# A change to a kernel

A Trainium2 kernel in Tile for eight cores. Each change is traced through the code before it is run; then its result is given, and at the end why.

## The inputs

From the reference program:

~~~python
kernel_name = 'mk_prb_d1_jaxref_r4_7a048c'
~~~

The reference program's inputs, by name, type and shape, before any split over the cores:

~~~text
L0_attn_x: bfloat16 [16, 512, 256]
L0_attn_w_down_q: bfloat16 [128, 256]
L0_attn_w_down_kv: bfloat16 [128, 256]
L0_attn_w_up_q: bfloat16 [1024, 128]
L0_attn_w_up_k: bfloat16 [1024, 128]
L0_attn_w_up_v: bfloat16 [1024, 128]
L0_attn_w_out: bfloat16 [256, 1024]
L0_attn_ln_scale: bfloat16 [256]
L0_attn_ln_bias: bfloat16 [256]
L0_ffn_centroids: bfloat16 [8, 256]
L0_ffn_ln_g: bfloat16 [256]
L0_ffn_ln_b: bfloat16 [256]
L0_ffn_w1: bfloat16 [8, 256, 1024]
L0_ffn_b1: bfloat16 [8, 1024]
L0_ffn_w2: bfloat16 [8, 1024, 256]
L0_ffn_b2: bfloat16 [8, 256]
~~~

## The kernel

This version passes the check below.

~~~python
from contextlib import nullcontext
import numpy as np
from statistics import NormalDist
import concourse.bass as bass
import concourse.tile as tile
from concourse import mybir
from concourse.kernels.custom_comms.mesh import tile_mesh_allgather_device
AF = mybir.ActivationFunctionType
ALU = mybir.AluOpType
AX = mybir.AxisListType
F32 = mybir.dt.float32
F16 = mybir.dt.float16
BF = mybir.dt.bfloat16
I32 = mybir.dt.int32
EPS = 1e-5
GROUPS = [list(range(8))]
SHARD = ("core_a", "core_b", "hbm")
T, E, C = 8192, 8, 1024
OFF = 14
STEPS = 2
FFN_AT = 9
OP0_AT = 14
def input_shard_spec():
    return {
        "L0_attn_x": (SHARD, None, None),
        "L0_ffn_w1": (SHARD, None, None),
        "L0_ffn_b1": (SHARD, None),
        "L0_ffn_w2": (SHARD, None, None),
        "L0_ffn_b2": (SHARD, None),
    }
def _consts():
    f = 1.0 / 10000.0 ** (np.arange(0, 64, 2, dtype=np.float32) / 64)
    f = np.concatenate([f, f])[::2]
    col = np.arange(512)
    ang = np.outer(f, ((col % 128) * 4 + col // 128).astype(np.float32))
    cos = np.concatenate([np.cos(ang)] * 4, 0).astype(np.float16)
    s = np.sin(ang)
    sin = np.concatenate([-s, s, -s, s], 0).astype(np.float16)
    nd = NormalDist()
    cf = np.zeros((128, 64), np.float32)
    for e in range(7):
        q = 1 / (8 - e)
        z = nd.inv_cdf(1 - q)
        cf[:, e] = z
        cf[:, 8 + e] = 1 / ((T - C * e) * nd.pdf(z))
        cf[:, 16 + e] = OFF * cf[:, 8 + e]
    for e in range(8):
        cf[:, 24 + e] = C * e - 1
    p = np.arange(128)
    for i in range(8):
        cf[:, 32 + i] = p * 8 + i
    cf[:, 40] = 8 * p
    iota = np.zeros((8, 128), np.float16)
    for i in range(8):
        iota[i] = p * 8 + i
    iota = np.broadcast_to(iota.reshape(1, 1024), (128, 1024)).astype(np.float16)
    tri = np.triu(np.ones((128, 128), np.float32), 1)
    ident = np.eye(128, dtype=np.float32)
    ones = np.ones((128, 128), np.float32)
    f32c = np.concatenate([cf, ident, tri, ones], 1)
    sel = np.zeros((128, 2, 128), np.float16)
    for j in range(2):
        sel[j, j] = 1
        sel[64 + j, j] = 1
    f16c = np.concatenate([cos, sin, iota, ident.astype(np.float16), sel.reshape(128, 256)], 1).astype(np.float16)
    return f32c, f16c
def kernel(tc: tile.TileContext, ins: dict, outs: list) -> None:
    nc = tc.nc
    V, S, PE, G = nc.vector, nc.scalar, nc.tensor, nc.gpsimd
    out = outs[0]
    f32c, f16c = _consts()
    d_f32 = nc.inline_tensor(f32c, name="cf32")
    d_f16 = nc.inline_tensor(f16c, name="cf16")
    fall = nc.dram_tensor("fall", [T, 256], BF)
    pid = nc.partition_id()
    hall = nc.dram_tensor("hall", [T, 256], F16)
    with tc.sbuf_pool(name="k", bufs=1) as kp, tc.sbuf_pool(name="w", bufs=2) as wp, \
            tc.sbuf_pool(name="st", bufs=3) as st, tc.psum_pool(name="ps", bufs=1) as pp:
        def ex_tile():
            return pp.tile([128, 2, 512], F32, name="ex", tag="ex", bufs=3)
        def mx_tile(dt=F32, n=512):
            if dt == F32:
                return pp.tile([128, 512], F32, name="mx", tag="av", bufs=1)[:, 0:n]
            return pp.tile([128, 2, 1024], dt, name="mx", tag="ex", bufs=3)[:, 0, 0:n]
        def rt_tile(n, dt=F32):
            return pp.tile([128, n], dt, name="rt", tag="rt", bufs=1)
        xt = kp.tile([128, 8, 256], BF, name="xt")
        xin = ins["L0_attn_x"].rearrange("b (p q) d -> b p q d", q=4)
        nc.sync.dma_start(out=xt[:, 0:4, :], in_=xin[0])
        nc.scalar.dma_start(out=xt[:, 4:8, :], in_=xin[1])
        rows = kp.tile([32, 128], BF, name="rows")
        def row_load(r0_, r1_, nm, pat):
            nc.sync.dma_start(out=rows[r0_:r1_, :], in_=ins["L0_" + nm].rearrange(pat, p=128))
        cf = kp.tile([128, 448], F32, name="cf")
        nc.sync.dma_start(out=cf[:], in_=d_f32[:, :])
        ch = kp.tile([128, 2048 + 128 + 256], F16, name="ch")
        row_load(0, 2, "attn_ln_scale", "(c p) -> c p")
        row_load(2, 4, "attn_ln_bias", "(c p) -> c p")
        row_load(4, 6, "ffn_ln_g", "(c p) -> c p")
        row_load(6, 8, "ffn_ln_b", "(c p) -> c p")
        row_load(8, 16, "ffn_b1", "o (c p) -> (o c) p")
        row_load(16, 32, "ffn_centroids", "e (c p) -> (e c) p")
        nc.scalar.dma_start(out=ch[:], in_=d_f16[:, :])
        wnat = kp.tile([128, 2, 256], BF, name="wnat")
        nc.sync.dma_start(out=wnat[:, 0, :], in_=ins["L0_attn_w_down_q"][:, :])
        nc.sync.dma_start(out=wnat[:, 1, :], in_=ins["L0_attn_w_down_kv"][:, :])
        early = kp.tile([128, 8192], BF, name="early", tag="big")
        unat = early[:, 0:3072].rearrange("p (k a j) -> p k a j", k=3, a=8)
        onat = early[:, 3072:5120].rearrange("p (a j) -> p a j", a=2)
        xT = early[:, 5120:7168].rearrange("p (c t) -> p c t", c=2)
        for k, n in enumerate(("q", "k", "v")):
            nc.sync.dma_start(out=unat[:, k], in_=ins["L0_attn_w_up_" + n].rearrange("(a p) j -> p a j", p=128))
        nc.sync.dma_start(out=onat, in_=ins["L0_attn_w_out"].rearrange("(a p) j -> p a j", p=128))
        w1 = kp.tile([128, 2, 1024], BF, name="w1")
        w2 = kp.tile([128, 8, 256], BF, name="w2")
        b2 = kp.tile([128, 256], BF, name="b2")
        def ffn_loads():
            nc.sync.dma_start(out=w1[:], in_=ins["L0_ffn_w1"].rearrange("o (c p) f -> p (o c) f", p=128))
            nc.sync.dma_start(out=w2[:], in_=ins["L0_ffn_w2"].rearrange("o (c p) f -> p (o c) f", p=128))
            nc.sync.dma_start(out=b2[:], in_=ins["L0_ffn_b2"][:, :].to_broadcast([128, 256]))
        zc, invc, tgc, ebc, iotar, pcol = (cf[:, 0:7], cf[:, 8:15], cf[:, 16:23], cf[:, 24:32], cf[:, 32:40], cf[:, 40:41])
        ident32, tri, ones32 = cf[:, 64:192], cf[:, 192:320], cf[:, 320:448]
        cosT, sinT, iota16 = ch[:, 0:512], ch[:, 512:1024], ch[:, 1024:2048]
        ident16 = ch[:, 2048:2176]
        sel16 = ch[:, 2176:2432].rearrange("p (j m) -> p j m", j=2)
        identb = kp.tile([128, 128], BF, name="identb")
        V.tensor_copy(out=identb[:], in_=ident32)
        onesb = kp.tile([128, 128], BF, name="onesb")
        V.memset(onesb[:], 1.0)
        avgb = kp.tile([128, 128], BF, name="avgb")
        G.memset(avgb[:], 1.0 / 128.0)
        warm = kp.tile([128, 1], F32, name="warm")
        V.memset(warm[:], 1.0)
        S.activation(out=warm[:], in_=warm[:], func=AF.Sqrt)
        mv = kp.tile([128, 8, 2], F32, name="mv")
        rr = kp.tile([128, 2, 8], F32, name="rr")
        hat = kp.tile([128, 8, 256], F16, name="hat", tag="hat")
        hT = kp.tile([128, 2, 1024], F16, name="hT")
        pc = kp.tile([128, 32], F32, name="pc")
        mcol = mv[:, :, 0:1].rearrange("p i o -> p (i o)")
        r0 = rr[:, 0, :]
        r1 = rr[:, 1, :]
        def norm_tokens(b):
            ts = slice(4 * b, 4 * b + 4)
            for i in range(4 * b, 4 * b + 4):
                bs = st.tile([128, 6], F32, name="bs")
                V.bn_stats(out=bs[:], in_=xt[:, i, :])
                V.bn_aggr(out=mv[:, i, :], in_=bs[:])
            vcol = mv[:, ts, 1:2].rearrange("p i o -> p (i o)")
            V.tensor_scalar(out=rr[:, 0, ts], in0=vcol, scalar1=1.0 + EPS, scalar2=EPS * EPS, op0=ALU.mult, op1=ALU.add)
            V.tensor_scalar(out=rr[:, 1, ts], in0=vcol, scalar1=EPS, scalar2=None, op0=ALU.add)
            S.activation(out=rr[:, :, ts], in_=rr[:, :, ts], func=AF.Sqrt)
            V.reciprocal(rr[:, :, ts], rr[:, :, ts])
            for i in range(4 * b, 4 * b + 4):
                V.tensor_scalar(out=hat[:, i, :], in0=xt[:, i, :], scalar1=mv[:, i, 0:1], scalar2=r0[:, i:i + 1], op0=ALU.subtract, op1=ALU.mult)
        def norm_transposes(b):
            tp = pp.tile([128, 2, 1024], F16, name="mx", tag="ex", bufs=3)
            for c in range(2):
                for i in range(4):
                    PE.transpose(tp[:, c, i * 128:(i + 1) * 128], hat[:, 4 * b + i, c * 128:(c + 1) * 128], ident16)
                dst = hT[:, c, b * 512:(b + 1) * 512]
                if c == 0:
                    S.activation(out=dst, in_=tp[:, c, 0:512], func=AF.Identity, scale=pc[:, c:c + 1], bias=pc[:, 2 + c:3 + c])
                else:
                    V.tensor_scalar(out=dst, in0=tp[:, c, 0:512], scalar1=pc[:, c:c + 1], scalar2=pc[:, 2 + c:3 + c], op0=ALU.mult, op1=ALU.add)
        norm_tokens(0)
        pc_ps = rt_tile(32, BF)
        PE.transpose(pc_ps[:], rows[:], identb[0:32, 0:32])
        V.tensor_copy(out=pc[:], in_=pc_ps[:])
        wdT = kp.tile([128, 2, 2, 128], BF, name="wdT")
        tp = mx_tile(BF, 512)
        for k in range(2):
            for c in range(2):
                PE.transpose(tp[:, (2 * k + c) * 128:(2 * k + c + 1) * 128], wnat[:, k, c * 128:(c + 1) * 128], identb[:])
        S.copy(out=wdT[:].rearrange("p a b c -> p (a b c)"), in_=tp[:])
        norm_transposes(0)
        wuT = kp.tile([128, 3, 1024], BF, name="wuT")
        def wu_unit(k):
            tp = mx_tile(BF, 1024)
            for a in range(8):
                PE.transpose(tp[:, a * 128:(a + 1) * 128], unat[:, k, a, :], identb[:])
            if k == 2:
                S.copy(out=wuT[:, k, :], in_=tp[:])
                return
            for eo in range(2):
                dst = wuT[:, k, :].rearrange("p (h o f) -> p o h f", o=2, f=32)[:, eo]
                src = tp[:].rearrange("p (h f o) -> p o h f", o=2, f=32)[:, eo]
                if k == 0:
                    S.activation(out=dst, in_=src, func=AF.Copy, scale=0.125)
                else:
                    V.tensor_copy(out=dst, in_=src)
        wu_unit(0)
        wu_unit(1)
        every = kp.tile([128, 8, 80], F32, name="every")
        def scores():
            gc = kp.tile([128, 2, 8], F32, name="gc")
            for c in range(2):
                V.tensor_scalar(out=gc[:, c, :], in0=pc[:, 16:32].rearrange("p (e c) -> p c e", c=2)[:, c, :],
                                scalar1=pc[:, 4 + c:5 + c], scalar2=None, op0=ALU.mult)
            gb = kp.tile([128, 2, 16], BF, name="gb")
            V.tensor_copy(out=gb[:, :, 0:8], in_=gc[:])
            V.tensor_tensor(out=gb[:, :, 8:16], in0=gc[:], in1=gb[:, :, 0:8], op=ALU.subtract)
            for c in range(2):
                tp = mx_tile(BF, 1024)
                for i in range(8):
                    PE.transpose(tp[:, i * 128:(i + 1) * 128], xt[:, i, c * 128:(c + 1) * 128], identb[:])
                S.copy(out=xT[:, c, :], in_=tp[:])
            sc = rt_tile(144)
            for i in range(8):
                for c in range(2):
                    PE.matmul(sc[:, i * 16:(i + 1) * 16], lhsT=xT[:, c, i * 128:(i + 1) * 128], rhs=gb[:, c, :], start=(c == 0), stop=(c == 1))
            for c in range(2):
                PE.matmul(sc[:, 128:144], lhsT=onesb[:], rhs=gb[:, c, :], start=(c == 0), stop=(c == 1))
            scs = kp.tile([128, 9, 2, 8], F32, name="scs")
            V.tensor_copy(out=scs[:].rearrange("p i h e -> p (i h e)"), in_=sc[:])
            sx = kp.tile([128, 9, 8], F32, name="sx")
            V.tensor_tensor(out=sx[:], in0=scs[:, :, 0, :], in1=scs[:, :, 1, :], op=ALU.add)
            own80 = kp.tile([128, 80], F32, name="own")
            own = own80[:, 0:64].rearrange("p (e i) -> p e i", e=8)
            tmp = kp.tile([128, 8, 8], F32, name="tmp")
            V.tensor_tensor(out=tmp[:], in0=mcol.unsqueeze(1).to_broadcast([128, 8, 8]), in1=sx[:, 8, :].unsqueeze(2).to_broadcast([128, 8, 8]), op=ALU.mult)
            V.tensor_tensor(out=tmp[:], in0=sx[:, 0:8, :].rearrange("p i e -> p e i"), in1=tmp[:], op=ALU.subtract)
            V.tensor_tensor(out=own, in0=tmp[:], in1=r0.unsqueeze(1).to_broadcast([128, 8, 8]), op=ALU.mult)
            V.tensor_tensor(out=tmp[:], in0=own, in1=own, op=ALU.mult)
            V.tensor_reduce(out=own80[:, 64:72], in_=own, axis=AX.X, op=ALU.add)
            V.tensor_reduce(out=own80[:, 72:80], in_=tmp[:], axis=AX.X, op=ALU.add)
            lp = rt_tile(16)
            PE.matmul(lp[:], lhsT=ones32, rhs=own80[:, 64:80], start=True, stop=True)
            ms = kp.tile([128, 16], F32, name="ms")
            V.tensor_scalar(out=ms[:], in0=lp[:], scalar1=1.0 / C, scalar2=None, op0=ALU.mult)
            V.tensor_scalar(out=own80[:, 64:72], in0=ms[:, 0:8], scalar1=1.0 / 8, scalar2=None, op0=ALU.mult)
            V.tensor_tensor(out=ms[:, 0:8], in0=ms[:, 0:8], in1=ms[:, 0:8], op=ALU.mult)
            V.tensor_tensor(out=ms[:, 8:16], in0=ms[:, 8:16], in1=ms[:, 0:8], op=ALU.subtract)
            V.tensor_scalar(out=ms[:, 8:16], in0=ms[:, 8:16], scalar1=1.0 / 64, scalar2=0.0, op0=ALU.mult, op1=ALU.max)
            S.activation(out=own80[:, 72:80], in_=ms[:, 8:16], func=AF.Sqrt)
            tile_mesh_allgather_device(tc, every[:], own80[:], "R p f -> S p R f", replica_groups=GROUPS)
        woT = kp.tile([128, 8, 256], BF, name="woT")
        base = kp.tile([128, 8, 256], F32, name="base")
        def wo_unit(a):
            tp = mx_tile(BF, 1024)
            for h in range(8):
                PE.transpose(tp[:, h * 128:(h + 1) * 128], onat[:, a, h * 128:(h + 1) * 128], identb[:])
            S.copy(out=woT[:, :, a * 128:(a + 1) * 128], in_=tp[:].rearrange("p (h o) -> p h o", h=8))
        def base_unit(i):
            G.tensor_scalar(out=base[:, i, :], in0=xt[:, i, :], scalar1=rc[:, 0, i:i + 1], scalar2=rc[:, 1, i:i + 1], op0=ALU.mult, op1=ALU.add)
        hg = kp.tile([128, 8, 256], F16, name="hg")
        fT = kp.tile([128, 2, 1024], F16, name="fT")
        gl = kp.tile([128, 8, 1024], F16, name="gl", tag="big")
        fo = kp.tile([128, 8, 256], BF, name="fo")
        fg = kp.tile([128, 8, 256], BF, name="fg", tag="hat")
        def ffn_gather():
            for i in range(8):
                G.indirect_dma_start(out=hg[:, i, :], out_offset=None, in_=hall[:, :], in_offset=bass.IndirectOffsetOnAxis(ap=tok[:, i:i + 1], axis=0))
        tok = kp.tile([128, 8], I32, name="tok")
        slot = kp.tile([128, 8], I32, name="slot")
        def routing():
            ev = every[:, :, 0:64].rearrange("p r (e i) -> p e r i", e=8)
            rtr = rt_tile(512)
            sg = kp.tile([128, 16], F32, name="sg")
            V.tensor_reduce(out=sg[:], in_=every[:, :, 64:80].rearrange("p r s -> p s r"), axis=AX.X, op=ALU.add)
            t0 = kp.tile([128, 7], F32, name="t0")
            inv = kp.tile([128, 7], F32, name="inv")
            tg = kp.tile([128, 7], F32, name="tg")
            V.tensor_tensor(out=t0[:], in0=zc, in1=sg[:, 8:15], op=ALU.mult)
            V.tensor_tensor(out=t0[:], in0=t0[:], in1=sg[:, 0:7], op=ALU.add)
            V.tensor_tensor(out=inv[:], in0=invc, in1=sg[:, 8:15], op=ALU.mult)
            V.tensor_tensor(out=tg[:], in0=tgc, in1=sg[:, 8:15], op=ALU.mult)
            O = kp.tile([128, 9, 64], F32, name="O")
            V.memset(O[:, 0, :], 0.0)
            V.memset(O[:, 8, :], 1.0)
            pend = []
            last = [None]
            def after():
                return tc.issue_after(last[0]) if last[0] is not None else nullcontext()
            def chain(op):
                last[0] = op.ins
                return op
            def flush():
                for f in pend:
                    f()
                pend.clear()
            def as_ri(ap):
                return ap.rearrange("p (r i) -> p r i", r=8)
            def masked(o_ap, e):
                m = st.tile([128, 64], F32, name="m", bufs=4)
                V.scalar_tensor_tensor(out=as_ri(m[:]), in0=as_ri(o_ap), scalar=-1e30, in1=ev[:, e], op0=ALU.mult, op1=ALU.add)
                return m
            def count(m, t, target, col):
                junk = st.tile([128, 64], F32, name="junk", bufs=4)
                cnt = st.tile([128, 1], F32, name="cnt", bufs=4)
                last[0] = V.tensor_scalar(out=junk[:], in0=m[:], scalar1=t, scalar2=-target / 128.0, op0=ALU.is_ge, op1=ALU.add, accum_out=cnt[:]).ins
                pend.append(lambda: PE.matmul(rtr[:, col:col + 1], lhsT=ones32, rhs=cnt[:], start=True, stop=True))
                return junk
            class StageA:
                def __init__(self, e, o_ap):
                    self.e, self.k = e, 0
                    self.m = masked(o_ap, e)
                    self.t = t0[:, e:e + 1]
                    self.ask()
                def ask(self):
                    count(self.m, self.t, C - OFF, 400 + self.k)
                def step(self):
                    tn = st.tile([128, 1], F32, name="tn", bufs=8)
                    V.scalar_tensor_tensor(out=tn[:], in0=rtr[:, 400 + self.k:401 + self.k], scalar=inv[:, self.e:self.e + 1], in1=self.t, op0=ALU.mult, op1=ALU.add)
                    self.t = tn[:]
                    self.k += 1
                    if self.k < STEPS:
                        self.ask()
                    else:
                        th = st.tile([128, 1], F32, name="that", bufs=4)
                        V.tensor_tensor(out=th[:], in0=self.t, in1=tg[:, self.e:self.e + 1], op=ALU.subtract)
                        self.that = th
            sel = kp.tile([128, 8, 64], F32, name="sel")
            cum = kp.tile([128, 8, 64], F32, name="cum")
            ne = kp.tile([128, 8], F32, name="ne")
            def scan(e):
                V.tensor_tensor(out=sel[:, e, :], in0=O[:, e + 1, :], in1=O[:, e, :], op=ALU.subtract)
                V.tensor_tensor_scan(out=cum[:, e, :], data0=ones32[:, 0:1].to_broadcast([128, 64]), data1=sel[:, e, :], initial=0.0, op0=ALU.mult, op1=ALU.add)
            def wait():
                yield
                yield
                flush()
                yield
            a = StageA(0, O[:, 0, :])
            yield from wait()
            a.step()
            yield from wait()
            a.step()
            for e in range(7):
                t = a.t
                m = masked(O[:, e, :], e)
                junk = count(m, t, C, 410)
                yield from wait()
                bm = st.tile([128, 64], F32, name="bm")
                V.scalar_tensor_tensor(out=bm[:], in0=junk[:], scalar=-1e30, in1=m[:], op0=ALU.mult, op1=ALU.add)
                t8 = st.tile([128, 8], F32, name="t8")
                V.max(out=t8[:], in_=bm[:])
                for j in range(3):
                    pend.append(lambda j=j: PE.matmul(rtr[:, j * 128:(j + 1) * 128], lhsT=t8[:, j:j + 1].to_broadcast([128, 128]), rhs=ident32, start=True, stop=True))
                kk = st.tile([128, 1], F32, name="kk")
                V.tensor_scalar(out=kk[:], in0=rtr[:, 410:411], scalar1=2.0, scalar2=385.0, op0=ALU.mult, op1=ALU.add)
                d3 = st.tile([128, 3], F32, name="d3")
                V.tensor_scalar(out=d3[:], in0=t8[:, 0:3], scalar1=t, scalar2=None, op0=ALU.subtract)
                nxt = None
                if e < 6:
                    oa = st.tile([128, 64], F32, name="oa")
                    V.scalar_tensor_tensor(out=oa[:], in0=m[:], scalar=a.that[:], in1=O[:, e, :], op0=ALU.is_ge, op1=ALU.add)
                    nxt = StageA(e + 1, oa[:])
                yield from wait()
                if nxt:
                    nxt.step()
                rk = st.tile([128, 3], F32, name="rk")
                for j in range(3):
                    jk = st.tile([128, 384], F16, name="jk", bufs=1)
                    S.activation(out=jk[:], in_=rtr[:, 0:384], func=AF.Sign, scale=-1.0, bias=t8[:, j:j + 1], accum_out=rk[:, j:j + 1])
                yield
                yield
                yield
                sv = st.tile([128, 1], F32, name="sv")
                eq2 = st.tile([128, 3], F32, name="eq2")
                with after():
                    V.scalar_tensor_tensor(out=eq2[:], in0=rk[:], scalar=kk[:], in1=d3[:], op0=ALU.is_equal, op1=ALU.mult, accum_out=sv[:])
                pend.append(lambda: PE.matmul(rtr[:, 411:412], lhsT=ones32, rhs=sv[:], start=True, stop=True))
                yield from wait()
                thr = st.tile([128, 1], F32, name="thr")
                V.tensor_tensor(out=thr[:], in0=rtr[:, 411:412], in1=t, op=ALU.add)
                V.scalar_tensor_tensor(out=O[:, e + 1, :], in0=m[:], scalar=thr[:], in1=O[:, e, :], op0=ALU.is_ge, op1=ALU.add)
                if nxt:
                    nxt.step()
                    a = nxt
                scan(e)
            scan(7)
            V.tensor_copy(out=ne[:], in_=cum[:, :, 63])
            yield
            yield
            lp = rt_tile(8)
            PE.matmul(lp[:], lhsT=tri, rhs=ne[:], start=True, stop=True)
            yield
            lo = kp.tile([128, 2, 8], F32, name="lo")
            V.tensor_copy(out=lo[:, 0, :], in_=lp[:])
            V.tensor_tensor(out=lo[:, 1, :], in0=lp[:], in1=ne[:], op=ALU.add)
            tab = kp.tile([128, 2, 65], F16, name="tab")
            lod = kp.tile([128, 2], F32, name="lod")
            V.tensor_copy(out=lod[:], in_=lo[:, :, bass.ds(pid, 1)].rearrange("p a o -> p (a o)"))
            V.tensor_scalar(out=tab[:, 0, 0:64], in0=cum[:, bass.ds(pid, 1), :].rearrange("p o c -> p (o c)"), scalar1=lod[:, 0:1], scalar2=None, op0=ALU.add)
            V.tensor_copy(out=tab[:, 0, 64:65], in_=pcol)
            V.tensor_scalar(out=tab[:, 1, :], in0=tab[:, 0, :], scalar1=-1.0, scalar2=None, op0=ALU.mult)
            gq = kp.tile([128, 2, 1024], F16, name="gq")
            for a in range(2):
                V.tensor_scalar(out=gq[:, a, :], in0=iota16, scalar1=lod[:, a:a + 1], scalar2=None, op0=ALU.is_ge)
            tokf = kp.tile([128, 8], F32, name="tokf")
            for h in range(2):
                yield
                yield
                ls = rt_tile(260)
                for j in range(4):
                    i = 4 * h + j
                    for a in range(2):
                        PE.matmul(ls[:, j * 65:(j + 1) * 65], lhsT=gq[:, a, i * 128:(i + 1) * 128], rhs=tab[:, a, :], start=(a == 0), stop=(a == 1))
                yield
                lv = ls[:].rearrange("p (j c) -> p j c", j=4)
                le = st.tile([128, 4, 64], F16, name="le")
                V.tensor_tensor(out=le[:], in0=lv[:, :, 0:64], in1=iotar[:, 4 * h:4 * h + 4].unsqueeze(2).to_broadcast([128, 4, 64]), op=ALU.is_le)
                cr = st.tile([128, 4], F32, name="cr")
                V.tensor_reduce(out=cr[:], in_=le[:], axis=AX.X, op=ALU.add)
                V.scalar_tensor_tensor(out=tokf[:, 4 * h:4 * h + 4], in0=cr[:], scalar=128.0, in1=lv[:, :, 64], op0=ALU.mult, op1=ALU.add)
                c3 = st.tile([128, 4], I32, name="c3")
                V.tensor_copy(out=c3[:], in_=cr[:])
                V.tensor_scalar(out=c3[:], in0=c3[:], scalar1=7, scalar2=None, op0=ALU.bitwise_and)
                V.scalar_tensor_tensor(out=tok[:, 4 * h:4 * h + 4], in0=c3[:], scalar=-127.0, in1=tokf[:, 4 * h:4 * h + 4], op0=ALU.mult, op1=ALU.add)
            ffn_gather()
            yield
            b8 = kp.tile([128, 8], F32, name="b8")
            V.tensor_tensor(out=b8[:], in0=lo[:, 0, :], in1=ebc, op=ALU.add)
            sl = kp.tile([128, 8, 8], F32, name="sl")
            V.tensor_tensor(out=sl[:], in0=cum[:, :, bass.ds(pid * 8, 8)], in1=b8[:].unsqueeze(2).to_broadcast([128, 8, 8]), op=ALU.add)
            V.tensor_tensor(out=sl[:], in0=sl[:], in1=sel[:, :, bass.ds(pid * 8, 8)], op=ALU.mult)
            slf = kp.tile([128, 8], F32, name="slf")
            V.tensor_reduce(out=slf[:], in_=sl[:].rearrange("p e i -> p i e"), axis=AX.X, op=ALU.add)
            V.tensor_copy(out=slot[:], in_=slf[:])
        def ffn_h1():
            for c in range(2):
                tp = mx_tile(F16, 1024)
                for i in range(8):
                    PE.transpose(tp[:, i * 128:(i + 1) * 128], hg[:, i, c * 128:(c + 1) * 128], ident16)
                S.activation(out=fT[:, c, :], in_=tp[:], func=AF.Identity, scale=pc[:, 4 + c:5 + c], bias=pc[:, 6 + c:7 + c])
                yield
            for f in range(8):
                hp = ex_tile()
                for h in range(2):
                    for c in range(2):
                        PE.matmul(hp[:, h, :], lhsT=w1[:, c, f * 128:(f + 1) * 128], rhs=fT[:, c, h * 512:(h + 1) * 512], start=(c == 0), stop=(c == 1))
                S.activation(out=gl[:, f, :], in_=hp[:].rearrange("p a b -> p (a b)"), func=AF.Gelu_apprx_tanh, bias=pc[:, 8 + f:9 + f])
                yield
        def ffn_w2():
            for i in range(8):
                fp = rt_tile(256)
                for f in range(8):
                    PE.matmul(fp[:], lhsT=gl[:, f, i * 128:(i + 1) * 128], rhs=w2[:, f, :], start=(f == 0), stop=False)
                PE.matmul(fp[:], lhsT=avgb[:], rhs=b2[:], start=False, stop=True)
                S.copy(out=fo[:, i, :], in_=fp[:])
                yield
            tile_mesh_allgather_device(tc, fall[:, :].rearrange("(r p i) d -> p r (i d)", r=8, p=128), fo[:].rearrange("p i d -> p (i d)"),
                                       "R p f -> S p R f", replica_groups=GROUPS)
            for i in range(8):
                G.indirect_dma_start(out=fg[:, i, :], out_offset=None, in_=fall[:, :], in_offset=bass.IndirectOffsetOnAxis(ap=slot[:, i:i + 1], axis=0))
            for i in range(8):
                G.tensor_tensor(out=base[:, i, :], in0=base[:, i, :], in1=fg[:, i, :], op=ALU.add)
            yield
        res = kp.tile([128, 8, 256], BF, name="res")
        cosb = cosT.unsqueeze(1).to_broadcast([128, 2, 512])
        sinb = sinT.unsqueeze(1).to_broadcast([128, 2, 512])
        class Batch:
            def __init__(self, b):
                self.b = b
                self.cT = wp.tile([128, 2, 512], F16, name="cT")
                self.Q1 = wp.tile([128, 2, 8, 512], F16, name="Q1")
                self.vv = wp.tile([128, 4, 16, 65], F16, name="vv")
                G.memset(self.vv[:, :, :, 64:65], 1.0)
                self.q2 = {}
            def qkv(self):
                cT, Q1, vv, b = self.cT, self.Q1, self.vv, self.b
                hp = ex_tile()
                for k in range(2):
                    for c in range(2):
                        PE.matmul(hp[:, k, :], lhsT=wdT[:, k, c, :], rhs=hT[:, c, b * 512:(b + 1) * 512], start=(c == 0), stop=(c == 1))
                S.copy(out=cT[:, 0, :], in_=hp[:, 0, :])
                (S.copy if b else V.tensor_copy)(out=cT[:, 1, :], in_=hp[:, 1, :])
                yield
                for g in range(4):
                    for k in range(2):
                        hp = ex_tile()
                        for j in range(2):
                            p = 2 * g + j
                            PE.matmul(hp[:, j, :], lhsT=wuT[:, k, p * 128:(p + 1) * 128], rhs=cT[:, k, :], start=True, stop=True)
                        (V.tensor_copy if k == 1 and b == 0 else S.copy)(out=Q1[:, k, 2 * g:2 * g + 2, :], in_=hp[:])
                        yield
                for kc in range(4):
                    hp = ex_tile()
                    for j in range(2):
                        PE.matmul(hp[:, j, :], lhsT=cT[:, 1, kc * 128:(kc + 1) * 128], rhs=wuT[:, 2, j * 512:(j + 1) * 512], start=True, stop=True)
                    S.copy(out=vv[:, kc, :, 0:64], in_=hp[:].rearrange("p a (h d) -> p (a h) d", d=64))
                    yield
            def swap(self, c, k):
                Q2 = wp.tile([128, 2, 512], F16, name="Q2", bufs=4)
                self.q2[(c, k)] = Q2
                for blk in range(4):
                    o = blk ^ 1
                    self.dma = nc.sync.dma_start(out=Q2[o * 32:(o + 1) * 32], in_=self.Q1[blk * 32:(blk + 1) * 32, k, 2 * c:2 * c + 2, :])
            def rope(self, c, k, e1, e2, e3=None):
                q1 = self.Q1[:, k, 2 * c:2 * c + 2, :]
                q2 = self.q2[(c, k)][:]
                e1.tensor_tensor(out=q1, in0=q1, in1=cosb, op=ALU.mult)
                yield
                e2.tensor_tensor(out=q2, in0=q2, in1=sinb, op=ALU.mult)
                yield
                (e3 or e2).tensor_tensor(out=q1, in0=q1, in1=q2, op=ALU.add)
                yield
        nms = [kp.tile([128, 4, 128], F16, name=f"nm{k}") for k in range(4)]
        for k in range(4):
            G.memset(nms[k][:], 0.0)
        def maxq(n, qc):
            Q1, p = Bs[n // 8].Q1, n % 8
            mp = ex_tile()
            for h in range(2):
                hs = slice(64 * h, 64 * h + 64)
                PE.matmul(mp[:, h, :], lhsT=Q1[hs, 0, p, qc * 128:(qc + 1) * 128], rhs=Q1[hs, 1, p, :], start=True, stop=True)
            o = nms[n % 4][:, qc, :].rearrange("p (h c) -> p h c", h=2)[:, :, 0]
            V.tensor_reduce(out=o, in_=mp[:], axis=AX.X, op=ALU.max, negate=True)
        def maxrow(n):
            nm = nms[n % 4]
            tp = pp.tile([128, 512], F16, name="tpm", tag="av" if n <= FFN_AT else "rt", bufs=1)
            for qc in range(4):
                PE.transpose(tp[:, qc * 128:(qc + 1) * 128], nm[:, qc, :], ident16)
            ng = st.tile([128, 512], F16, name="ng", bufs=2)
            S.copy(out=ng[:], in_=tp[:])
            return ng
        def expk(Q1, P, ng, p, kc):
            hp = ex_tile()
            for h in range(2):
                hs = slice(64 * h, 64 * h + 64)
                PE.matmul(hp[:, h, :], lhsT=Q1[hs, 1, p, kc * 128:(kc + 1) * 128], rhs=Q1[hs, 0, p, :], start=True, stop=False)
            for h in range(2):
                hs = slice(64 * h, 64 * h + 64)
                PE.matmul(hp[:, h, :], lhsT=sel16[hs, 0, :], rhs=ng[hs, :], start=False, stop=True)
            S.activation(out=P[:, kc], in_=hp[:], func=AF.Exp)
        norms = []
        vvset = G.memset(onesb[0:1, 0:1], 1.0)
        class AV:
            def __init__(self, P, vv, p, oT, last):
                self.P, self.vv, self.p, self.oT, self.last = P, vv, p, oT, last
                self.oo = st.tile([128, 4, 2, 64], F16, name="oo")
                self.k = 0
            def step(self):
                h = self.k
                self.k += 1
                av = pp.tile([128, 4, 65], F32, name="av", tag="av", bufs=1)
                for qc in range(4):
                    for kc in range(4):
                        PE.matmul(av[:, qc, :], lhsT=self.P[:, kc, h, qc * 128:(qc + 1) * 128], rhs=self.vv[:, kc, 2 * self.p + h, :], start=(kc == 0), stop=(kc == 3))
                rl = st.tile([128, 4], F32, name="rl", bufs=4)
                if self.last:
                    V.reciprocal(rl[:], av[:, :, 64])
                    V.tensor_tensor(out=self.oo[:, :, h, :], in0=av[:, :, 0:64], in1=rl[:].unsqueeze(2).to_broadcast([128, 4, 64]), op=ALU.mult)
                else:
                    au = st.tile([128, 4, 65], F32, name="au")
                    S.copy(out=au[:], in_=av[:])
                    with tc.high_priority():
                        V.reciprocal(rl[:], au[:, :, 64])
                        norms.append(G.tensor_tensor(out=self.oo[:, :, h, :], in0=au[:, :, 0:64], in1=rl[:].unsqueeze(2).to_broadcast([128, 4, 64]), op=ALU.mult))
            def finish(self, n):
                tp = pp.tile([128, 512], F16, name="tpo", tag="av" if n < FFN_AT else "rt", bufs=1)
                for qc in range(4):
                    PE.transpose(tp[:, qc * 128:(qc + 1) * 128], self.oo[:, qc].rearrange("p h d -> p (h d)"), ident16)
                S.copy(out=self.oT[:, self.p, :], in_=tp[:])
        def outproj(b, oT):
            fin = kp.tile([128, 2, 8, 512], BF, name="fin", tag="big")
            for qc in range(4):
                op = rt_tile(256) if (b == 0 or qc % 2) else mx_tile(F32, 256)
                for a in range(8):
                    PE.matmul(op[:], lhsT=oT[:, a, qc * 128:(qc + 1) * 128], rhs=woT[:, a, :], start=(a == 0), stop=(a == 7))
                yield
                i = 4 * b + qc
                V.tensor_tensor(out=res[:, i, :], in0=op[:], in1=base[:, i, :], op=ALU.add)
                if qc % 2:
                    tile_mesh_allgather_device(tc, fin[:, qc // 2], res[:, i - 1:i + 1, :].rearrange("p i d -> p (i d)"), "R p f -> S p R f", replica_groups=GROUPS)
                    nc.sync.dma_start(out=of[b, :, :, qc - 1:qc + 1, :], in_=fin[:, qc // 2].rearrange("p r (q d) -> p r q d", q=2))
        of = out.rearrange("b s d -> (b s) d").rearrange("(r b p q) d -> b p r q d", r=8, b=2, q=4)
        def run_all(gen):
            for _ in gen:
                pass
        B0, B1 = Batch(0), Batch(1)
        Bs = (B0, B1)
        def b1_units():
            g = B1.qkv()
            next(g)
            yield
            for c in range(4):
                for k in range(2):
                    next(g)
                    B1.swap(c, k)
                    yield
            for _ in g:
                yield
        def b1_rope():
            for c in range(4):
                for k in range(2):
                    yield from B1.rope(c, k, G, G, V)
        q0 = B0.qkv()
        next(q0)
        for c in range(4):
            for k in range(2):
                next(q0)
                B0.swap(c, k)
        norm_tokens(1)
        rc = kp.tile([128, 2, 8], F32, name="rc")
        V.tensor_scalar(out=rc[:, 0, :], in0=r1, scalar1=2.0, scalar2=1.0, op0=ALU.mult, op1=ALU.add)
        V.scalar_tensor_tensor(out=rc[:, 1, :], in0=mcol, scalar=-2.0, in1=r1, op0=ALU.mult, op1=ALU.mult)
        scores()
        for k in range(2):
            run_all(B0.rope(0, k, V, V))
        norm_transposes(1)
        for i in range(8):
            base_unit(i)
        wu_unit(2)
        run_all(q0)
        oTs = [wp.tile([128, 8, 512], F16, name="oT") for _ in range(2)]
        rt = routing()
        bg = b1_units()
        pr = b1_rope()
        h1 = w2g = op0 = None
        todo = [(n, qc) for n in range(16) for qc in range(4)][::-1]
        def adv_max(upto):
            if todo and todo[-1][0] <= upto:
                maxq(*todo.pop())
        with tc.manual_schedule(engines={mybir.EngineType.Activation, mybir.EngineType.PE}):
            for qc in range(4):
                adv_max(15)
            for k in range(2):
                run_all(B0.rope(1, k, G, V))
            ng = maxrow(0)
            prev = prev2 = prev3 = None
            def route():
                if n >= 1 or kc == 3:
                    with tc.high_priority():
                        next(rt, None)
            for n in range(16):
                b, p = n // 8, n % 8
                Q1, vv = Bs[b].Q1, Bs[b].vv
                P = wp.tile([128, 4, 2, 512], F16, name="P")
                if n in (0, 1):
                    for k in range(2):
                        run_all(B0.rope(2 + n, k, G, V))
                if n == 4:
                    with tc.issue_after(B1.dma.ins):
                        ffn_loads()
                if n == 3:
                    tile_mesh_allgather_device(tc, hall[:, :].rearrange("(r p i) d -> p r (i d)", r=8, p=128), hat[:].rearrange("p i d -> p (i d)"),
                                               "R p f -> S p R f", replica_groups=GROUPS)
                for kc in range(4):
                    expk(Q1, P, ng, p, kc)
                    route()
                    adv_max(n + 2 + (n > FFN_AT))
                    if n < 4 and kc == 3:
                        adv_max(n + 2)
                    next(bg, None)
                    route()
                    if n >= 1:
                        for _ in range(1 + kc % 2):
                            with tc.issue_after(norms[-2].ins if len(norms) > 1 else vvset.ins):
                                next(pr, None)
                    if n == 4 and kc < 2:
                        wo_unit(kc)
                    if prev3 and kc == 0:
                        prev3.finish(n)
                    if prev and kc % 2:
                        prev.step()
                    if w2g:
                        next(w2g, None)
                    if kc == (3 if n == 0 else 2) and n < 15:
                        ngn = maxrow(n + 1)
                    if n == FFN_AT and kc > 1:
                        if kc == 2:
                            run_all(rt)
                            hg1 = ffn_h1()
                        next(hg1)
                    if op0:
                        next(op0, None)
                    route()
                prev3, prev2, prev = prev2, prev, AV(P, vv, p, oTs[b], n == 15)
                ng = ngn
                if n == FFN_AT:
                    for _ in hg1:
                        adv_max(n + 5)
                    w2g = ffn_w2()
                if n == OP0_AT:
                    op0 = outproj(0, oTs[0])
            prev3.finish(16)
            prev.step()
            prev2.finish(16)
            prev.step()
            prev.finish(16)
            run_all(op0)
            run_all(outproj(1, oTs[1]))
~~~

## The check

Each version is built for the chip and then run in the instruction-level simulator with its race detector on. The run must end, and the outputs must be finite and agree with the reference within bounds. A version can fail by a data race, a semaphore race, a deadlock, NaN or inf, wrong values, a read of memory that it has not written, or a refusal by the build. The simulator fills memory that was never written with NaN and refuses most reads of bytes that still belong to an earlier tile. Tile gives a tile its slot at its first write; tiles of one tag take their slots in the order in which the code first writes them, while other ready work may be reordered; a deadlock over slots is found when the kernel is built. The race detector takes semaphore waits and drains, with what follows from them, as order. Queue order serves between TensorE's matmuls and transposes, except in the row-tile case below; on another engine it does not order a compute instruction's write after an earlier compute instruction's read, whatever the distance. It also counts as data races, when nothing orders them, two engines on one PSUM bank and 32-partition quadrant, reads included; two matmuls from different row tiles of one tiling mode into one bank and quadrant; and two Pool instructions in which different Q7 cores both read or both write the same 16 partitions, the cores being counted from each operand's start partition. A wait on an engine's compute instruction covers its earlier compute instructions. Most reads of SBUF or PSUM bytes last written under another tensor's name are refused, padding included.

## Change 1, to the kernel above

~~~diff
--- before.py
+++ after.py
@@ -525,6 +525,7 @@
                 PE.matmul(hp[:, h, :], lhsT=sel16[hs, 0, :], rhs=ng[hs, :], start=False, stop=True)
             S.activation(out=P[:, kc], in_=hp[:], func=AF.Exp)
         norms = []
+        late = []
         vvset = G.memset(onesb[0:1, 0:1], 1.0)
         class AV:
             def __init__(self, P, vv, p, oT, last):
@@ -545,9 +546,10 @@
                 else:
                     au = st.tile([128, 4, 65], F32, name="au")
                     S.copy(out=au[:], in_=av[:])
-                    with tc.high_priority():
+                    def norm():
                         V.reciprocal(rl[:], au[:, :, 64])
                         norms.append(G.tensor_tensor(out=self.oo[:, :, h, :], in0=au[:, :, 0:64], in1=rl[:].unsqueeze(2).to_broadcast([128, 4, 64]), op=ALU.mult))
+                    late.append(norm)
             def finish(self, n):
                 tp = pp.tile([128, 512], F16, name="tpo", tag="av" if n < FFN_AT else "rt", bufs=1)
                 for qc in range(4):
@@ -582,10 +584,16 @@
                     yield
             for _ in g:
                 yield
-        def b1_rope():
-            for c in range(4):
-                for k in range(2):
-                    yield from B1.rope(c, k, G, G, V)
+        def b1_rope(t):
+            i, j = divmod(t - 5, 4)
+            if j == 0 and 0 <= i < 8:
+                mults[i] = B1.rope(i // 2, i % 2, G, G, V)
+                for _ in range(2):
+                    with tc.issue_after(norms[-2].ins if len(norms) > 1 else vvset.ins):
+                        next(mults[i])
+            if j == 1 and 0 <= i - 1 < 8:
+                run_all(mults[i - 1])
+        mults = {}
         q0 = B0.qkv()
         next(q0)
         for c in range(4):
@@ -607,13 +615,12 @@
         oTs = [wp.tile([128, 8, 512], F16, name="oT") for _ in range(2)]
         rt = routing()
         bg = b1_units()
-        pr = b1_rope()
         h1 = w2g = op0 = None
         todo = [(n, qc) for n in range(16) for qc in range(4)][::-1]
         def adv_max(upto):
             if todo and todo[-1][0] <= upto:
                 maxq(*todo.pop())
-        with tc.manual_schedule(engines={mybir.EngineType.Activation, mybir.EngineType.PE}):
+        with tc.manual_schedule(engines={mybir.EngineType.Activation, mybir.EngineType.PE, mybir.EngineType.DVE}):
             for qc in range(4):
                 adv_max(15)
             for k in range(2):
@@ -622,8 +629,7 @@
             prev = prev2 = prev3 = None
             def route():
                 if n >= 1 or kc == 3:
-                    with tc.high_priority():
-                        next(rt, None)
+                    next(rt, None)
             for n in range(16):
                 b, p = n // 8, n % 8
                 Q1, vv = Bs[b].Q1, Bs[b].vv
@@ -640,15 +646,14 @@
                 for kc in range(4):
                     expk(Q1, P, ng, p, kc)
                     route()
+                    while late:
+                        late.pop(0)()
                     adv_max(n + 2 + (n > FFN_AT))
                     if n < 4 and kc == 3:
                         adv_max(n + 2)
                     next(bg, None)
                     route()
-                    if n >= 1:
-                        for _ in range(1 + kc % 2):
-                            with tc.issue_after(norms[-2].ins if len(norms) > 1 else vvset.ins):
-                                next(pr, None)
+                    b1_rope(4 * n + kc)
                     if n == 4 and kc < 2:
                         wo_unit(kc)
                     if prev3 and kc == 0:
@@ -675,6 +680,8 @@
                     w2g = ffn_w2()
                 if n == OP0_AT:
                     op0 = outproj(0, oTs[0])
+            while late:
+                late.pop(0)()
             prev3.finish(16)
             prev.step()
             prev2.finish(16)
~~~

### Trace

1. The diff, hunk by hunk.
 - `late = []`: a Python list of deferred closures.
 - `AV.step`: the `V.reciprocal(rl…)` and the `G.tensor_tensor` into `oo` move into `norm()`, which is queued. Touches tags `rl` (4 slots), `au` (3), `oo` (3); `high_priority` goes.
 - `b1_rope(t)`: a function of t = 4n+kc replaces the generator. Touches B1's `Q1` and tag `Q2` (4 slots).
 - `pr` is removed.
 - `manual_schedule` gains `EngineType.DVE`.
 - `route()` loses `high_priority`.
 - The loop body drains `late` after the first `route()` and calls `b1_rope(4 * n + kc)`.
 - After the loop, `late` is drained before `prev3.finish(16)`.

2. Does a deferred norm use the right objects? `h = self.k`, `rl` and `au` are locals of one `step` call, so each closure keeps its own. `prev.step()` runs at kc 1 and 3. The kc 1 norm is emitted at kc 2, and the kc 3 norm at kc 0 of the next n, where the drain stands before `prev3.finish(n)`. The steps for AV(m) fall in n = m+1, its last norm in n = m+2 kc 0, and its finish in n = m+3 kc 0. For AV(14) the last norm comes from the drain after the loop, and `prev2.finish(16)` follows it. AV(15) has `last` true and never defers. The reads of `oo` come after its writes in the code.

3. Do the slots of `oo`, `au` and `rl` hold? AV(m).oo is first written at n = m+1 kc 2. AV(m-3) is finished at n = m kc 0, earlier. Each `au` is consumed before the next `step`. These close.

4. Rope indices. `divmod(t - 5, 4)`: t=0 gives (-2, 3), nothing. t=1 gives (-1, 0), rejected by `0 <= i`. t=5 gives (0, 0): two `next` calls emit both G multiplies of rope(0,0). t=10 gives (1, 1): `run_all(mults[0])` emits the V add. A middle trip, t=21, gives i=4: rope(2,0), with its add at t=26. The last multiplies are at t=33 (i=7) and the last add at t=38 (n=9, kc=2). All eight ropes are emitted.

5. Are swaps emitted before their ropes, and ropes before their readers? `next(bg)` at t=0 emits `cT`, and unit i with its swap comes at t=i+1, before t=5+4i. Heads n=14 and 15 need ropes 6 and 7, whose adds come at t=34 and t=38. Inside the loop over n, the first bound that admits `maxq(14, …)` is that of `adv_max(n + 5)` after the kc loop of n=9, past t=39. Heads 8 and 9 need adds at t=10 and 14; `adv_max(n + 2)` permits 8 at n=6, t=24. No old values are read.

6. Could `Q2` lock up? B1 swap 4 (t=5) needs swap 0's slot, freed by the add at t=10; swap 7 needs the add at t=22. The writers are `nc.sync` DMAs, and SP is not among the manual engines. The adds that free the slots depend on no later swap. `ffn_loads` follows the last swap, and `w1` is needed only at n=9. No cycle here.

7. Tag `rt` has one slot, used among others by `rtr`, `lp`, `ls`, `fp`, later `tpm`/`tpo`, and `outproj`. Does routing leave it before `finish(9)`? The yields are 6 + 7·12 + 2 + 1 + 6 + 1 = 100. The calls are 3 in n=0 and 12 per n after, so 99 through n=8. Call 100, the first `route()` of n=9 kc 0, emits the last reads of `ls`. `prev3.finish(9)` comes later in the same kc. That closes.

8. Now the same slot near the end, with DVE in code order. `op0 = outproj(0, oTs[0])` is set after n=14, so `next(op0, None)` runs four times in n=15. Each call stops at the `yield` between the matmuls and the reader.
 - kc 0: matmuls of qc 0 into `op`.
 - kc 1: V reads qc 0; matmuls of qc 1.
 - kc 2: V reads qc 1; matmuls of qc 2.
 - kc 3: V reads qc 2; matmuls of qc 3.
 For b=0, `rt_tile(256) if (b == 0 or qc % 2)` always picks `rt`. So the qc 3 `op` holds the only `rt` slot at the end of the loop, and its reader `V.tensor_tensor(out=res[:, i, :], in0=op[:], …)` is not yet emitted.

9. What follows in code order? First the `late` drain, with AV(14)'s reciprocal. Then `prev3.finish(16)`: `tag="av" if n < FFN_AT else "rt"` with n=16 gives `rt`, `bufs=1`. Its first PE transpose needs the slot that qc 3's `op` holds, so it must wait for that V read.

10. Where does that V read stand on DVE? It is emitted by `run_all(op0)`, after `prev.step()`, `prev2.finish(16)`, `prev.step()` and `prev.finish(16)`. Both steps belong to AV(15) with `self.last` true, so each emits `V.reciprocal(rl[:], av[:, :, 64])` and a V multiply. These precede the read in DVE's code order.

11. Can those reciprocals run first? They read `av`, written by PE matmuls in `prev.step()`. PE is also manual, and those matmuls stand behind the transposes of `prev3.finish(16)`. The loop is therefore: the PE transpose into `tpo` waits for the V read of qc 3's `op`; that read is behind `V.reciprocal` in DVE order; the reciprocal waits for AV(15)'s matmuls; those are behind the transpose in PE order.

12. Does the old version show the same loop? There DVE was not in the manual set, so the qc 3 read could be taken as soon as its matmuls were done, ahead of the reciprocals. That freed `rt` for the transpose. The new engine entry removes that freedom. Could another slot serve? `rt_tile` and `tpo` both name `bufs=1`. Could the read be emitted sooner? No hunk moves `run_all(op0)`; the last hunk adds only the `late` drain, which issues no step of `op0`.

13. Remaining places. `maxq` emits its V reduce directly after its matmuls, so the three `ex` slots are freed in order. In `ffn_w2`, `S.copy` reads `fp` before the yield. `outproj(1, …)` under `run_all` emits each read before the next matmuls. The new G operands are SBUF tiles (`au`, `rl`, `oo`), as GpSimd's lack of PSUM access in the Trainium skill's "PSUM — Partial Sum Buffer" demands.

14. Weighing: the rope and norm rearrangements close. The cycle over the single `rt` slot follows from the order of four printed calls and needs no timing, so it holds on every schedule that keeps PE and DVE in code order. A slot cycle is met at build, before any value or race can be judged. The forecast is a deadlock found while scheduling.

Verdict before the run: it deadlocks (chance of passing: 4 in 100).

### Result

The version deadlocked.

~~~text
concourse.bass_interp.DeadlockException: Deadlock detected!
Tile tpo_2860 (needed by I-2861, InstMatmult from kernel.py::556) is waiting for a slot of tag 'rt' of pool 'ps' (bufs=1); all of that tag's slots are held by rt_2848.
If the tiles on a line above must be live at the same time, raise bufs= for their tag or give some of them another tag.
Core 0, ins I-2862, InstMatmult from kernel.py::556 deadlocked waiting for instruction I-2861, InstMatmult from kernel.py::556 to start in instruction I-2862
Core 0, ins I-2863, InstMatmult from kernel.py::556 deadlocked waiting for instruction I-2861, InstMatmult from kernel.py::556 to start in instruction I-2863
Core 0, ins I-2865, InstTensorCopy from kernel.py::557 deadlocked waiting for instruction I-2862, InstMatmult from kernel.py::556 to complete in instruction I-2865
Core 0, ins I-2865, InstTensorCopy from kernel.py::557 deadlocked waiting for instruction I-2864, InstMatmult from kernel.py::556 to complete in instruction I-2865
Core 0, ins I-2865, InstTensorCopy from kernel.py::557 deadlocked waiting for instruction I-2863, InstMatmult 
~~~

## Trying a fix

Steps 8 to 11 found it: `tpo_2860` is the tile of `prev3.finish(16)`, I-2861 its first transpose, and `rt_2848`, holding tag `rt` (`bufs=1`), the qc 3 `op`. Adding `EngineType.DVE` closed the loop; the read must be emitted before that transpose. The message is cut.

~~~diff
--- before.py
+++ after.py
@@ -683,4 +683,5 @@
             while late:
                 late.pop(0)()
+            run_all(op0)
             prev3.finish(16)
             prev.step()
@@ -688,4 +689,3 @@
             prev.step()
             prev.finish(16)
-            run_all(op0)
             run_all(outproj(1, oTs[1]))
~~~

The qc 3 read now precedes AV(15)'s reciprocals on DVE and needs only matmuls already emitted and `base`, whose additions were emitted at n=12. `rt` is then free for all three `finish(16)` calls, and `outproj(1, …)` reads each `op` before the next. The all-gather of `fin` moves earlier but keeps its order. No tile is added. A race or wrong values hidden by the deadlock remain possible; the closed slot order weighs more. Chance of passing: 84 in 100.

The patched version passed the check.

The run confirms that emitting the qc 3 read ahead of AV(15)'s reciprocals cures the deadlock; it was not run on a chip. "the read must be emitted before that transpose" is too strict: between `prev3.finish(16)` and `prev.step()`, still ahead of those reciprocals, would serve by the code. The patch keeps every hunk of the change. On DVE it only swaps an order: in change 1 that read stood behind AV(15)'s reciprocals, and now they stand behind it.

## Why change 1 failed

An engine in `tc.manual_schedule` runs its instructions in code order, so the reader that frees a one-slot PSUM tile may not stand behind an instruction that depends on the next tile of that tag, whether through data or through another manual engine's code order. Here it is the latter: the reciprocals read `av`, whose matmuls stand behind the `tpo` transposes on PE. The rule comes from the engine list and `bufs=1` in the code. In the first kernel DVE was outside that list, so the qc 3 read could run ahead of the reciprocals written before it, and the slot came free.

On a chip. The build stops while the instructions are being ordered, so no program exists and nothing reaches a chip.

The trace in hindsight. Steps 8 to 11 decided it. The DVE half of the loop is not in the printed part of the message and rests on the code; the passing run, which moved only `run_all(op0)`, bears it out.

Recounted: 100 routing yields with call 100 at n = 9 kc 0, adds at t = 10 to 38, and the swaps in steps 5 and 6 all agree with the code. The patched version keeps the rope, norm and `late` hunks, so its pass in the simulator settles the doubts of steps 2 to 7 for the check, though not hunk by hunk.

To carry over. When an engine is added to `manual_schedule`, check each generator that yields between filling a single-slot PSUM tile and reading it: the read must be written before any instruction of that engine that depends on the next request for that tag, through data or through the code order of another manual engine.
